# A change to a kernel

A Trainium2 kernel in raw Bass. Each change is traced through the code before it is run; then its result is given, and at the end why.

## The inputs

From the reference program:

~~~python
kernel_name = 'mk_cond_resid_d1_seqx_r4_ac04f9'
~~~

The reference program's inputs, by name, type and shape:

~~~text
x: float32 [32, 64, 1024]
cond_512: float32 [32, 128]
L0_cond_weights: float32 [4, 64, 64, 3]
L0_cond_biases: float32 [4, 64]
L0_cond_mod_w: float32 [4, 64, 128]
L0_cond_mod_b: float32 [4, 64]
~~~

## The kernel

This version passes the check below. Parts that the changes do not touch are left out, as marked.

~~~python
from contextlib import ExitStack
import concourse.bass as bass
from concourse import mybir
F32 = mybir.dt.float32
ACT = mybir.ActivationFunctionType
ALU = mybir.AluOpType
AX_X = mybir.AxisListType.X
P = 128
BLUR = (1, 3, 3, 1)
BLURS = (1, 6, 15, 20, 15, 6, 1)
V_A0, V_B0, V_E1, V_E2, V_D3, V_SB1, V_SB2, V_SQ1, NVEC = range(9)
W_S0, W_E1, W_ID, W_E2, W_A0, W_D3, W_C, NPV = range(8)
B_T, B_S, B_U, B_SS, NB = 0, 9, 13, 17, 19
def modulated_conv_kernel(nc, x, cond, weights, biases, mod_w, mod_b, out):
    B, C, L = x.shape
    LAYERS, _, _, K = weights.shape
    STYLE = cond.shape[1]
    QUADS = B // 4
    SCALE2 = 1.0 / (C * K * K)
    SCALE = float(SCALE2 ** 0.5)
    EPS = 1e-8
    BP = B + 2
    NR, NF, NH, NT = 5, 9, 7, 9
    EDGE = 4
    WXE, WX0, WY, WZ = EDGE + 5, EDGE + 3, EDGE + 2, EDGE + 1
    PADL = 4
    XW = L + 16
    ND, NI, NQ = 518, 258, 256
    LATE = 2
    NX, NO_T, NW = 4, 4, 2
    ctx = ExitStack()
    with ctx:
        def sb(name, shape, dt=F32):
            return ctx.enter_context(nc.sbuf_tensor(name, shape, dt))
        def ps(name, shape):
            return ctx.enter_context(nc.psum_tensor(name, shape, F32))
        def sem(name):
            return ctx.enter_context(nc.semaphore(name))
        def bufs(make, name, n, *a):
            return [make(f"{name}{s}", *a) for s in range(n)]
        ident = sb("ident", [P, P])
# ... lines 42 to 48 left out
        mbias, bias = biases2[:, 0], biases2[:, 1]
# ... lines 50 to 82 left out
        ze = sb("ze", [P, 2, B, WZ + 1])
# ... lines 84 to 86 left out
        oep = sb("oep", [P, B // 2, 2, EDGE])
        xin = bufs(sb, "xin", NX, [P, 2, XW])
        d_sb = bufs(sb, "d_sb", 2, [P, 2, 2, ND])
        dd_sb = sb("dd_sb", [P, 2, 2, 2, NI])
        dx_sb = bufs(sb, "dx_sb", 2, [P, 2, 2, NI])
        x3 = sb("x3", [P, 2, NI])
        A_sb = bufs(sb, "A_sb", 2, [P, 2, K, C])
        R_sb = bufs(sb, "R_sb", 2, [P, 2, NR, C])
        H_sb = sb("H_sb", [P, 2, NH, C])
        Tw = bufs(sb, "Tw", NW, [P, NB, 2, C])
        di_sb = sb("di_sb", [P, 2, C])
        t_sb = bufs(sb, "t_sb", 2, [P, 2, NQ])
        s_sb = sb("s_sb", [P, 2, NQ, 2])
        e_sb = sb("e_sb", [P, 2, 2, NQ, 2])
        ot = bufs(sb, "ot", NO_T, [P, 2, L])
        p_c = bufs(ps, "p_c", 2, [P, 2, 512])
        p_k = ps("p_k", [P, 2, 512])
        p_h = ps("p_h", [P, 2, 512])
        p_x, p_y = p_c
        padded = sem("padded")
        warm_made = sem("warm_made")
        zeroed = sem("zeroed")
        ident_made = sem("ident_made")
# ... lines 110 to 140 left out
        dx_made = sem("dx_made")
        x3_made = sem("x3_made")
        a2_done = sem("a2_done")
        bc2_done = sem("bc2_done")
        a13_done = sem("a13_done")
        bc1_done = sem("bc1_done")
        bc3_done = sem("bc3_done")
        t_made = sem("t_made")
        s_made = sem("s_made")
        e_made = sem("e_made")
        y02_made = sem("y02_made")
        y13_made = sem("y13_made")
        edge_put = sem("edge_put")
        edge_added = sem("edge_added")
        stored = bufs(sem, "stored", NO_T)
        def wait(eng, s, value):
            if value > 0:
                eng.wait_ge(s, value)
        def view(a, offset, dims):
            return bass.AP(a.tensor, a.offset + offset, [list(a.ap[0])] + [list(n) for n in dims])
        def col(v, n):
            return vec[:, v, n:n + 1]
        def pcol(v, n):
            return pvec[:, v, n:n + 1]
        def bank_bc1(q):
            return p_c[(q + 1) % 2] if q + 1 < QUADS else p_k
        def bank_bc3(q):
            return p_c[q % 2] if q + 1 < QUADS else p_h
        def add_ident(eng, q):
            wait(eng, T_ident, q)
            eng.tensor_tensor(di_sb[:], ident2[:].unsqueeze(1).to_broadcast([P, 2, C]),
                              pvec[:, W_ID, 2 * q:2 * q + 2].unsqueeze(2).to_broadcast([P, 2, C]), ALU.mult)\
                .then_inc(di_made, 1)
            eng.wait_ge(T_evac, 4 * (q + 1))
            eng.wait_ge(di_made, q + 1)
            w = Tw[q % NW][:, 4]
            eng.tensor_tensor(w, w, di_sb[:], ALU.add).then_inc(T_ident, 1)
        def sum_blocks(eng, q):
            w = Tw[q % NW]
            eng.wait_ge(T_ident, q + 1)
            eng.tensor_tensor(w[:, B_S:B_S + 4], w[:, 8:0:-2], w[:, 7:0:-2], ALU.add).then_inc(T_sums, 1)
            blk = 2 * C
            eng.wait_ge(T_sums, 3 * q + 1)
            eng.tensor_tensor(w[:, B_SS:B_SS + 2], w[:, B_S:B_S + 4:2], w[:, B_S + 1:B_S + 4:2], ALU.add).then_inc(T_sums, 1)
            a = w[:]
            eng.tensor_tensor(w[:, B_U:B_U + 4].rearrange("p (a b) j c -> p a b (j c)", b=2),
                              view(a, 8 * blk, ((-4 * blk, 2), (-blk, 2), (1, blk))),
                              view(a, 6 * blk, ((-4 * blk, 2), (-blk, 2), (1, blk))), ALU.add).then_inc(T_sums, 1)
        def make_dx(eng, q):
            eng.wait_ge(padded, NX)
            eng.wait_ge(x_loaded[q % NX], 32 * (q // NX + 1))
            wait(eng, bc2_done, q - 1)
            a = xin[q % NX][:]
            eng.tensor_tensor(dx_sb[q % 2][:], view(a, 1, ((XW, 2), (4, 2), (4, NI))),
                              view(a, 3, ((XW, 2), (0, 2), (4, NI))), ALU.subtract).then_inc(dx_made, 1)
        def store_sample(eng, q, i, j):
            eng.wait_ge(y02_made, 2 * q + i + 1)
            eng.wait_ge(y13_made, 2 * q + i + 1)
            eng.wait_ge(edge_put, q + 1)
            eng.dma_start(out[4 * q + 2 * j + i], ot[q % NO_T][j * C:(j + 1) * C, i]).then_inc(stored[q % NO_T], 16)
        block = ctx.enter_context(nc.Block())
        @block.gpsimd
        def _(pool):
            pool.memset(ident[:], 0.0).then_inc(zeroed, 1)
            pool.wait_ge(zeroed, 1)
            pool.affine_select(out=ident[:], in_=ident[:], compare_op=ALU.not_equal, fill=1.0, base=0,
                               pattern=[[-1, P]], channel_multiplier=1).then_inc(ident_made, 1)
            pool.wait_ge(ident_made, 1)
            pool.tensor_tensor(ident2[:], ident[:, 0:C], ident[:, C:P], ALU.add).then_inc(ident2_made, 1)
            for t in (z_st, xe, x0e, ye, ze, y_st):
                pool.memset(t[:], 0.0).then_inc(zeroed, 1)
            for j, v in enumerate(BLUR):
                pool.memset(coef[:, j], v / 4).then_inc(coef_made, 1)
            pool.wait_ge(zeroed, 7)
            pool.wait_ge(coef_made, len(BLUR))
            pool.wait_ge(made["a0"], 2)
            pool.wait_ge(copied["w2T"], 1)
# ... lines 218 to 229 left out
            for k in range(K):
                pool.tensor_tensor(prod[:, k], wn[:, 1, :, k].unsqueeze(1).to_broadcast([C, n, C]),
                                   coef[:].to_broadcast([C, n, C]), ALU.mult).then_inc(blur_step, 1)
            pool.wait_ge(T_sums, 3)
            for k in range(K):
                pool.wait_ge(blur_step, K + k)
                pool.tensor_tensor(y_st[0:C, k:k + n], y_st[0:C, k:k + n], prod[:, k], ALU.add).then_inc(blur_step, 1)
            pool.wait_ge(blur_step, 2 * K)
            pool.tensor_copy(y_st[C:P, 4:6], y_st[0:C, 2:4]).then_inc(made["y_st"], 1)
            pool.wait_ge(made["y_st"], 1)
            n_edge = [0]
            def edge_step(ins):
                n_edge[0] += 1
                ins.then_inc(edge_added, 1)
                pool.wait_ge(edge_added, n_edge[0])
            def add_offset(dst, v, width):
                rows = dst.shape[0]
                for side in range(2):
                    d = dst[:, side, :, 1 - side:1 - side + width]
                    edge_step(pool.tensor_tensor(d, d, vec[0:rows, v, 0:B].unsqueeze(2).to_broadcast([rows, B, width]),
                                                 ALU.add))
            def finish_x0():
                pool.wait_ge(made["e_read"], 2)
                add_offset(x0e[0:C], V_B0, WX0)
                pool.tensor_copy(x0e[C:P, :, :, 0:WX0], x0e[0:C, :, :, 1:WX0 + 1]).then_inc(made["x0e"], 1)
                pool.wait_ge(made["x0e"], 1)
            def finish_y():
                pool.wait_ge(made["e_read"], 4)
                add_offset(ye[:], V_SB1, WY)
                for rows, side, n in ((slice(0, C), 0, 1), (slice(C, P), 1, WY - 1)):
                    pool.tensor_tensor(ye[rows, side, :, n], ye[rows, side, :, n], vec[rows, V_SQ1, 0:B], ALU.add)\
                        .then_inc(made["ye"], 1)
                    pool.wait_ge(made["ye"], 2 if side else 1)
            def finish_z():
                pool.wait_ge(made["e_read"], 6)
                add_offset(ze[:], V_SB2, WZ)
                edge_step(pool.tensor_tensor(xe[:], xe[:], bias[0:C, 3:4].unsqueeze(1).unsqueeze(1)
                                             .to_broadcast([C, 2, B, WXE]), ALU.add))
            def finish_out():
                pool.wait_ge(made["e_read"], 8)
                for side in range(2):
                    d = oe[:, :, side, :]
                    first = 4 if side else 1
                    edge_step(pool.tensor_tensor(d, d, xe[:, side, :, first:first + EDGE], ALU.add))
                for h in range(2):
                    of = oe[:].rearrange("c (q j i) s e -> c q j (i s e)", j=2, i=2)[:, :, h]
                    pool.tensor_copy(oep[h * C:(h + 1) * C].rearrange("c (q i) s e -> c q (i s e)", i=2), of)\
                        .then_inc(made["oep"], 1)
            def put_edges(q):
                pool.wait_ge(made["oep"], 2)
                wait(pool, stored[q % NO_T], 32 * (q // NO_T))
                ends = view(ot[q % NO_T][:], 0, ((L, 2), (L - EDGE, 2), (1, EDGE)))
                pool.tensor_copy(ends, oep[:, 2 * q:2 * q + 2]).then_inc(edge_put, 1)
# ... lines 283 to 300 left out
        def _(sp):
            sp.dma_start(mwn[:], mod_w.rearrange("(t l) c s -> (l c) t s", t=2)).then_inc(mw_loaded, 16)
            sp.dma_start(wn[:], weights.rearrange("l o i k -> o l i k")).then_inc(w_loaded, 16)
            def load(q, j):
                wait(sp, x3_made, q - NX + 1)
                wait(sp, d_made, q - NX + 1)
                wait(sp, dx_made, q - NX + 1)
                b = 4 * q + 2 * j
                sp.dma_start(xin[q % NX][:, j, PADL:PADL + L], x[b:b + 2].rearrange("a c l -> (a c) l"))\
                    .then_inc(x_loaded[q % NX], 16)
            def store(q, j):
                sp.wait_ge(y02_made, 2 * q + 2)
                sp.wait_ge(y13_made, 2 * q + 2)
                sp.wait_ge(edge_put, q + 1)
                b = 4 * q + 2 * j
                sp.dma_start(out[b:b + 2].rearrange("i c l -> c i l"), ot[q % NO_T][j * C:(j + 1) * C])\
                    .then_inc(stored[q % NO_T], 16)
            for q in range(2):
                for j in range(2):
# ... lines 320 to 325 left out
            for q in range(QUADS):
                if q + 3 < QUADS:
                    sp.wait_ge(a2_done, q + 1)
                    for j in range(2):
                        load(q + 3, j)
# ... lines 331 to 335 left out
            for s in range(NO_T):
                n = len(range(s, QUADS, NO_T))
                sp.wait_ge(stored[s], 32 * n + (32 if s == (QUADS - 1) % NO_T else 0))
        @block.tensor
        def _(pe):
            def transposed(l, bank, c0):
                for k in range(K):
                    ins = pe.matmul(bank[0:C, c0 + k * C:c0 + (k + 1) * C], wn[:, l, :, k], ident[0:C, 0:C],
                                    start=True, stop=True)
                return ins
            def blurred_taps(even, odd, k):
                for h in range(2):
                    pe.matmul(even[h * C:(h + 1) * C, 0:5 * C], wn[:, 1, :, k], cid2[0:C, 2 - k:2 - k + 9:2, :],
                              start=(k == 0), stop=(k == K - 1), skip_group_check=True)
                    ins = pe.matmul(odd[h * C:(h + 1) * C, 0:4 * C], w1n[C:P, :, k], cid2[C:P, 3 - k:3 - k + 7:2, :],
                                    start=(k == 0), stop=(k == K - 1), skip_group_check=True)
                return ins
            def blurred_halves(l, bank, cid, n):
                for k in range(K):
                    for h in range(2):
                        b0 = 2 + h - k
                        ins = pe.matmul(bank[h * C:(h + 1) * C, 0:n * C], wn[:, l, :, k],
                                        cid[:, b0:b0 + 2 * n - 1:2, :], start=(k == 0), stop=(k == K - 1),
                                        skip_group_check=True)
                return ins
# ... lines 361 to 371 left out
            for h in range(2):
                ins = pe.matmul(p_h[h * C:(h + 1) * C, 1, 0:2 * LAYERS], bn[:], ident[0:2 * LAYERS, 0:2 * LAYERS],
                                start=True, stop=True)
            ins.then_inc(put["bias"], 1)
            pe.wait_ge(w_loaded, 16)
            pe.wait_ge(made["cid"], 1)
# ... lines 378 to 382 left out
            ins.then_inc(put["style"], 1)
            def sums_turned(half):
                pe.wait_ge(made["wsum"], 2 - half)
                for l in (2 * half, 2 * half + 1):
                    ins = pe.transpose(p_k[0:C, half, l * C:(l + 1) * C], wsum[:, l, :], ident[0:C, 0:C])
                ins.then_inc(put["wsumT"], 1)
# ... lines 389 to 391 left out
            for half in (1, 0):
                pe.wait_ge(copied["wsumT"], 2 - half)
                pe.wait_ge(made["style2"], 1)
                for l in (2 * half, 2 * half + 1):
                    ins = pe.matmul(p_k[0:C, half, 256 + l * B:256 + (l + 1) * B], wsumT[:, l], style2[:, l, :],
                                    start=True, stop=True)
                ins.then_inc(put["demod"], 1)
            blurred_taps(p_h[:, 0], p_y[:, 0], 2).then_inc(put["FT"], 1)
            for a in range(K):
                for h in range(2):
# ... lines 402 to 406 left out
            def compose_R(q, bank):
                pe.wait_ge(A_made, 2 * (q + 1))
                if q > 1:
                    pe.wait_ge(T_evac, 4 * q)
                for b in range(K):
                    for i in range(2):
                        for j in range(2):
                            rows = slice(j * C, (j + 1) * C)
                            ins = pe.matmul(bank[i * C:(i + 1) * C, j, b * C:(b + K) * C], V_st[rows, K - 1 - b, :],
                                            A_sb[q % 2][rows, i], start=(b == 0), stop=(b == K - 1),
                                            skip_group_check=True)
                ins.then_inc(R_done, 1)
            def compose_H(q):
                pe.wait_ge(R_evac, 2 * (q + 1))
                if q > 0:
                    pe.wait_ge(T_evac, 4 * q - 2)
                for f in range(NF):
                    par = f % 2
                    n = 3 - par
                    to = (f + par) // 2
                    for i in range(2):
                        rows = slice(i * C, (i + 1) * C)
                        for j in range(2):
                            ins = pe.matmul(p_k[j * C:(j + 1) * C, i, to * C:(to + n) * C], F_st[rows, f, :],
                                            R_sb[q % 2][rows, j, par::2], start=(f == 0), stop=(f == NF - 1),
                                            skip_group_check=True)
                ins.then_inc(H_done, 1)
            def compose_T(q):
                pe.wait_ge(H_evac, 2 * (q + 1))
                wait(pe, T_evac, 4 * q)
                if q == 0:
                    pe.wait_ge(copied["W0_st"], 2)
                    pe.wait_ge(R_evac, 4)
                if 2 <= q <= 3:
                    pe.wait_ge(made["e_read"], 2 * (q + 1))
                for k, first, n in ((2, 0, NH), (1, 1, NH), (0, 2, NH - 1)):
                    for i in range(2):
                        for j in range(2):
                            rows = slice(j * C, (j + 1) * C)
                            pe.matmul(p_h[i * C:(i + 1) * C, j, first * C:(first + n) * C], W0_st[rows, k, :],
                                      H_sb[rows, i, 0:n], start=(k == 2), stop=(k == 0), skip_group_check=True)
                for i in range(2):
                    for j in range(2):
                        rows = slice(j * C, (j + 1) * C)
                        ins = pe.matmul(p_k[i * C:(i + 1) * C, j, NH * C:(NH + 1) * C], W0_st[rows, 0, :],
                                        H_sb[rows, i, NH - 1], start=True, stop=True, skip_group_check=True)
                ins.then_inc(T_done, 1)
            def part(q, bank, blocks, moving):
                for n, blk in enumerate(blocks):
                    for i in range(2):
                        rows = slice(i * C, (i + 1) * C)
                        for j in range(2):
                            ins = pe.matmul(bank[j * C:(j + 1) * C, i], Tw[q % NW][rows, blk, j, :],
                                            moving(rows, j, n), start=(n == 0), stop=(n == len(blocks) - 1),
                                            skip_group_check=True)
                return ins
            def parity(bank, h):
                return bank[:, :, h::2]
            def half(bank, h):
                return bank[:, :, h * NQ:(h + 1) * NQ]
            def product_a2(q):
                bank = p_c[q % 2]
                pe.wait_ge(T_sums, 3 * q + 2)
                wait(pe, y02_made, 2 * q)
                pe.wait_ge(x3_made, q + 1)
                part(q, bank[:, :, 0:NQ], (B_SS, B_SS + 1, 0), lambda rows, j, n: x3[rows, j, n:n + NQ]).then_inc(a2_done, 1)
            def product_bc2(q):
                bank = p_c[(q + 1) % 2]
                pe.wait_ge(dx_made, q + 1)
                wait(pe, y13_made, 2 * q)
                a = dx_sb[q % 2]
                part(q, parity(bank, 0), (B_S, B_S + 2, 0), lambda rows, j, n: a[rows, j, 0, n:n + NQ])
                part(q, parity(bank, 1), (B_S + 1, B_S + 3), lambda rows, j, n: a[rows, j, 1, n:n + NQ]).then_inc(bc2_done, 1)
            def product_a13(q):
                bank = p_c[q % 2]
                pe.wait_ge(d_made, q + 1)
                pe.wait_ge(t_made, 2 * (q + 1))
                pe.wait_ge(T_sums, 3 * (q + 1))
                def odd(of):
                    return lambda rows, j, n: d_sb[q % 2][rows, j, of, 1 + 2 * n:1 + 2 * n + 2 * NQ - 1:2]
                part(q, half(bank, 0), (B_U, B_U + 2, 0), odd(0))
                part(q, half(bank, 1), (B_U + 1, B_U + 3), odd(1)).then_inc(a13_done, 1)
            def product_bc1(q):
                bank = bank_bc1(q)
                pe.wait_ge(dd_made, q + 1)
                if q + 1 < QUADS:
                    pe.wait_ge(s_made, 2 * (q + 1))
                part(q, parity(bank, 0), (8, 4, 0), lambda rows, j, n: dd_sb[rows, j, 0, 0, n:n + NQ])
                part(q, parity(bank, 1), (6, 2), lambda rows, j, n: dd_sb[rows, j, 0, 1, n:n + NQ]).then_inc(bc1_done, 1)
            def product_bc3(q):
                bank = bank_bc3(q)
                if q + 1 < QUADS:
                    pe.wait_ge(e_made, 4 * (q + 1))
                part(q, parity(bank, 0), (7, 3), lambda rows, j, n: dd_sb[rows, j, 1, 0, n:n + NQ])
                part(q, parity(bank, 1), (5, 1), lambda rows, j, n: dd_sb[rows, j, 1, 1, n:n + NQ]).then_inc(bc3_done, 1)
            p_e = p_h[:, 0]
            def edge_x0():
                pe.wait_ge(made["xse"], 2)
                pe.wait_ge(copied["w0T"], 1)
                for k in range(K):
                    for side in range(2):
                        ins = pe.matmul(p_y[side * C:(side + 1) * C, 0, 0:B * WX0], w0T[:, k, :],
                                        xse[:, side, :, k:k + WX0], start=(k == 0), stop=(k == K - 1),
                                        skip_group_check=True)
                ins.then_inc(put["x0e"], 1)
            def edge_y():
                pe.wait_ge(made["x0e"], 1)
                pe.wait_ge(made["y_st"], 1)
                pe.wait_ge(T_evac, 8)
                for k, rows in ((0, P), (2, C)):
                    c = 4 - 2 * k
                    ins = pe.matmul(p_e[:, 0:2 * B * WY], y_st[0:rows, c:c + 2, :].rearrange("p a c -> p (a c)"),
                                    x0e[0:rows, :, :, k:k + WY], start=(k == 0), stop=(k == 2))
                ins.then_inc(put["ye"], 1)
            def edge_z():
                pe.wait_ge(made["ye"], 2)
                for k in range(3):
                    ins = pe.matmul(p_e[:, 0:2 * B * WZ], z_st[:, k, :], ye[:, :, :, k:k + WZ],
                                    start=(k == 0), stop=(k == 2))
                ins.then_inc(put["ze"], 1)
            def edge_out():
                pe.wait_ge(edge_added, 6)
                pe.wait_ge(T_evac, 12)
                for k in range(3):
                    for side in range(2):
                        ins = pe.matmul(p_e[side * C:(side + 1) * C, 0:B * EDGE], o_st[:, k, :],
                                        ze[:, side, :, k:k + EDGE], start=(k == 0), stop=(k == 2),
                                        skip_group_check=True)
                ins.then_inc(put["oe"], 1)
# ... lines 536 to 538 left out
            pe.wait_ge(copied["F_st"], 2)
            pe.wait_ge(made["bias"], 1)
            compose_R(1, p_h)
            pe.wait_ge(made["vec"], 1)
# ... lines 543 to 559 left out
            for k in range(3):
                for h in range(2):
                    ins = pe.matmul(p_y[h * C:(h + 1) * C, 1, 0:B], o_st[:, k, :], zc[:], start=(k == 0),
                                    stop=(k == 2), skip_group_check=True)
            ins.then_inc(put["oc"], 1)
            for q in range(QUADS):
                product_a2(q)
                if 0 < q < QUADS - 1:
                    compose_H(q + 1)
                if q == 0:
                    pe.wait_ge(made["e_read"], 2)
                    pe.wait_ge(made["c"], 2)
                if q == 1:
                    edge_z()
                product_bc2(q)
                if q + 1 < QUADS:
                    compose_T(q + 1)
                product_a13(q)
                if q == 0:
                    edge_y()
                product_bc1(q)
                if q + 2 < QUADS:
                    compose_R(q + 2, p_k)
                if q == 1:
                    edge_out()
                product_bc3(q)
        @block.scalar
        def _(act):
            def copy(o, a, signal=act_step, scale=1.0):
                act.activation(o, a, ACT.Copy, scale=scale).then_inc(signal, 1)
            act.dma_start(cn[:], cond).then_inc(cond_loaded, 16)
            act.dma_start(w1n[C:P], weights[1]).then_inc(w1_loaded, 16)
# ... lines 592 to 595 left out
            def copy_taps(l, to, name):
                for h in range(2):
                    copy(to[h * C:(h + 1) * C], wn[:, l].rearrange("o i k -> o k i"), copied[name])
# ... lines 599 to 613 left out
            copy(G_mv[:], p_y[:, 1, 0:K * C].rearrange("p (a c) -> p a c", c=C), copied["G_mv"])
            def make_A(q):
                wait(act, R_done, q - 1)
                for i in range(2):
                    act.activation(A_sb[q % 2][:, i], G_mv[:], ACT.Copy, scale=pcol(W_E2, 2 * q + i)).then_inc(A_made, 1)
            def evac_R(q, bank):
                act.wait_ge(R_done, q + 1)
                wait(act, H_done, q - 1)
                for j in range(2):
                    act.activation(R_sb[q % 2][:, j], bank[:, j, 0:NR * C].rearrange("p (a c) -> p a c", c=C), ACT.Copy,
                                   scale=pcol(W_E1, 2 * q + j)).then_inc(R_evac, 1)
            def evac_H(q):
                act.wait_ge(H_done, q + 1)
                wait(act, T_done, q)
                for i in range(2):
                    act.activation(H_sb[:, i], p_k[:, i, 0:NH * C].rearrange("p (a c) -> p a c", c=C), ACT.Copy,
                                   scale=pcol(W_A0, 2 * q + i)).then_inc(H_evac, 1)
            def evac_T(q):
                act.wait_ge(T_done, q + 1)
                wait(act, bc3_done, q - NW + 1)
                for j in range(2):
                    act.activation(Tw[q % NW][:, 8, j], p_k[:, j, NH * C:(NH + 1) * C], ACT.Copy,
                                   scale=pcol(W_S0, 2 * q + j)).then_inc(T_evac, 1)
                for j in range(2):
                    act.activation(Tw[q % NW][:, 0:8, j], p_h[:, j, 0:8 * C].rearrange("p (a c) -> p a c", c=C), ACT.Copy,
                                   scale=pcol(W_S0, 2 * q + j)).then_inc(T_evac, 1)
            def make_x3(q):
                act.wait_ge(padded, NX)
                act.wait_ge(x_loaded[q % NX], 32 * (q // NX + 1))
                wait(act, a2_done, q)
                act.activation(x3[:], view(xin[q % NX][:], 3, ((XW, 2), (4, NI))), ACT.Copy).then_inc(x3_made, 1)
            def evac_t(q):
                act.wait_ge(a2_done, q + 1)
                wait(act, s_made, 2 * (q - 1))
                for i in range(2):
                    act.activation(t_sb[q % 2][:, i], p_c[q % 2][:, i, 0:NQ], ACT.Identity, bias=pcol(W_C, 2 * q + i),
                                   scale=pcol(W_D3, 2 * q + i)).then_inc(t_made, 1)
            act.wait_ge(made["e2"], 2)
            act.wait_ge(copied["G_mv"], 1)
            make_A(0)
            act.wait_ge(put["FT"], 1)
            copy(F_st[:, 0:NF:2], p_h[:, 0, 0:5 * C].rearrange("p (a c) -> p a c", c=C), copied["F_st"], 1.0 / 32)
            make_A(1)
            copy(F_st[:, 1:NF:2], p_y[:, 0, 0:4 * C].rearrange("p (a c) -> p a c", c=C), copied["F_st"], 1.0 / 32)
            act.wait_ge(made["e1"], 2)
            evac_R(0, p_k)
            act.wait_ge(put["w2T"], 1)
            copy(w2T[:], p_x[0:C, 0, 256:256 + 3 * C].rearrange("p (k c) -> p k c", c=C), copied["w2T"])
# ... lines 662 to 667 left out
            act.wait_ge(put["oT"], 1)
            copy(o_st[:], p_y[:, 1, 0:3 * C].rearrange("p (a c) -> p a c", c=C), copied["o_st"], 0.125)
            make_x3(0)
            act.wait_ge(made["s0"], 2)
            evac_T(0)
            make_A(2)
            evac_H(1)
            act.wait_ge(made["c"], 2)
            for q in range(QUADS):
                evac_t(q)
                if 0 < q < QUADS - 1:
                    evac_H(q + 1)
                if q + 1 < QUADS:
                    make_x3(q + 1)
                    evac_T(q + 1)
                if q + 2 < QUADS:
                    evac_R(q + 2, p_k)
                if q + 3 < QUADS:
                    make_A(q + 3)
            for i in range(2):
                store_sample(act, QUADS - 1, i, 1)
        @block.vector
        def _(dve):
            n_step = [0]
            n_made = {}
            last = [None]
            def step(ins, name=None):
                if name:
                    ins.then_inc(made[name], 1)
                    n_made[name] = n_made.get(name, 0) + 1
                    last[0] = (made[name], n_made[name])
                else:
                    n_step[0] += 1
                    ins.then_inc(dve_step, 1)
                    last[0] = (dve_step, n_step[0])
            def then():
                dve.wait_ge(*last[0])
            def tt(o, a, b, op, name=None):
                step(dve.tensor_tensor(o, a, b, op), name)
            def ts(o, a, s1, s2=None, op0=ALU.mult, op1=ALU.bypass, name=None):
                if s2 is None:
                    step(dve.tensor_scalar(o, a, s1, None, op0), name)
                else:
                    step(dve.tensor_scalar(o, a, s1, s2, op0, op1), name)
            def stt(o, a, s1, b, op0, op1, name=None):
                step(dve.scalar_tensor_tensor(out=o, in0=a, scalar=s1, in1=b, op0=op0, op1=op1), name)
# ... lines 714 to 727 left out
            for of in (slice(2, 4), slice(0, 2)):
# ... lines 729 to 731 left out
                if of.start == 2:
                    dve.wait_ge(put["bias"], 1)
                    ts(biases2[:].rearrange("p j l -> p (j l)"), p_h[:, 1, 0:2 * LAYERS], 1.0, name="bias")
            halves = [slice(h * C, (h + 1) * C) for h in range(2)]
            def gi(a, h):
                return a[:, h::2]
            def gj(a, h):
                return a.rearrange("p (q j i) -> p q j i", j=2, i=2)[:, :, h]
            def pgi(v, h):
                return pvec[halves[h], v]
            def pgj(v, h):
                return pvec[halves[h], v].rearrange("p (q i) -> p q i", i=2)
            dve.wait_ge(put["style"], 1)
            dve.wait_ge(made["bias"], 1)
            for h, rows in enumerate(halves):
                tt(style[rows], p_x[0:C, 1, 0:LAYERS * B].rearrange("p (l b) -> p l b", b=B),
# ... lines 748 to 760 left out
            def demodulation(l0, l1):
                of = slice(l0, l1)
                step(dve.reciprocal(dr[:, of], dq[:, of]))
                then()
                tt(da[:, of], dr[:, of], dt_[:, of], ALU.mult)
                then()
                stt(da[:, of], da[:, of], -0.5 * SCALE, dr[:, of], ALU.mult, ALU.mult)
                then()
                stt(dm[:, of], da[:, of], 1.5 * SCALE, dr[:, of], ALU.add, ALU.mult)
                then()
            def make_d(q):
                dve.wait_ge(padded, NX)
                dve.wait_ge(x_loaded[q % NX], 32 * (q // NX + 1))
                wait(dve, a13_done, q - 1)
                wait(dve, dd_made, q - 1)
                a = xin[q % NX][:]
                dve.tensor_tensor(d_sb[q % 2][:], view(a, 0, ((XW, 2), (2, 2), (2, ND))),
                                  view(a, 1, ((XW, 2), (0, 2), (2, ND))), ALU.subtract).then_inc(d_made, 1)
            def make_dd(q):
                dve.wait_ge(d_made, q + 1)
                wait(dve, bc3_done, q)
                a = d_sb[q % 2][:]
                dve.tensor_tensor(dd_sb[:].rearrange("p j t s n -> p (j t) s n"), view(a, 0, ((ND, 4), (2, 2), (2, NI))),
                                  view(a, 1, ((ND, 4), (0, 2), (2, NI))), ALU.subtract).then_inc(dd_made, 1)
            def make_s(q):
                dve.wait_ge(bc2_done, q + 1)
                wait(dve, e_made, 4 * q)
                for i in range(2):
                    dve.wait_ge(t_made, 2 * q + i + 1)
                    dve.scalar_tensor_tensor(out=s_sb[:, i], in0=p_c[(q + 1) % 2][:, i].rearrange("p (n h) -> p n h", h=2),
                                             scalar=pcol(W_D3, 2 * q + i),
                                             in1=t_sb[q % 2][:, i].unsqueeze(2).to_broadcast([P, NQ, 2]),
                                             op0=ALU.mult, op1=ALU.add).then_inc(s_made, 1)
            def make_e(q):
                dve.wait_ge(a13_done, q + 1)
                wait(dve, y13_made, 2 * q)
                for i in range(2):
                    dve.wait_ge(s_made, 2 * q + i + 1)
                    for w in range(2):
                        dve.scalar_tensor_tensor(out=e_sb[:, i, w],
                                                 in0=p_c[q % 2][:, i, w * NQ:(w + 1) * NQ].unsqueeze(2)
                                                 .to_broadcast([P, NQ, 2]),
                                                 scalar=pcol(W_D3, 2 * q + i), in1=s_sb[:, i],
                                                 op0=ALU.mult, op1=ALU.add).then_inc(e_made, 1)
            def finish(q, par, bank, done, signal):
                dve.wait_ge(done, q + 1)
                wait(dve, stored[q % NO_T], 32 * (q // NO_T))
                n = 2 * NQ - 4
                for i in range(2):
                    dve.wait_ge(e_made, 4 * q + 2 * i + par + 1)
                    dve.scalar_tensor_tensor(out=ot[q % NO_T][:, i, 4 + par:4 + par + 2 * n - 1:2], in0=bank[:, i, 2:2 + n],
                                             scalar=pcol(W_D3, 2 * q + i),
                                             in1=e_sb[:, i, par].rearrange("p n h -> p (n h)")[:, 2:2 + n],
                                             op0=ALU.mult, op1=ALU.add).then_inc(signal, 1)
            def scale_edge(stage, p_stage, dst, scale, width):
                rows = dst.shape[0]
                dve.wait_ge(put[stage], 1)
                for side in range(2):
                    tt(dst[:, side, :, 1 - side:1 - side + width], p_stage(side, width),
                       vec[0:rows, scale, 0:B].unsqueeze(2).to_broadcast([rows, B, width]), ALU.mult, "e_read")
            def one_after_the_other(side, width):
                return p_h[:, 0, side * B * width:(side + 1) * B * width].rearrange("p (b n) -> p b n", n=width)
            def one_below_the_other(bank):
                return lambda side, width: bank[side * C:(side + 1) * C, 0, 0:B * width]\
                    .rearrange("p (b n) -> p b n", n=width)
            def edge_out():
                dve.wait_ge(put["oe"], 1)
                for side in range(2):
                    tt(oe[:, :, side, :], one_below_the_other(p_h)(side, EDGE),
                       vec[0:C, V_D3, 0:B].unsqueeze(2).to_broadcast([C, B, EDGE]), ALU.mult, "e_read")
# ... lines 831 to 870 left out
            dve.wait_ge(zeroed, 7)
            scale_edge("x0e", one_below_the_other(p_y), x0e[0:C], V_A0, WX0)
            dve.wait_ge(made["d3"], 2)
            dve.wait_ge(put["oc"], 1)
            for h, rows in enumerate(halves):
                tt(pgj(W_C, h), gj(p_y[rows, 1, 0:B], h), pgj(W_D3, h), ALU.mult)
            then()
            for h, rows in enumerate(halves):
                ts(pvec[rows, W_C], pvec[rows, W_C], bias[rows, 3:4], None, ALU.add, name="c")
            make_d(0)
            for q in range(QUADS):
                make_s(q)
                if q == 0:
                    make_dd(0)
                elif q + 1 < QUADS:
                    make_d(q + 1)
                make_e(q)
                if q == 0:
                    scale_edge("ye", one_after_the_other, ye[:], V_E1, WY)
                finish(q, 0, bank_bc1(q), bc1_done, y02_made)
                if q == 1:
                    edge_out()
                finish(q, 1, bank_bc3(q), bc3_done, y13_made)
                if q == 0:
                    make_d(1)
                if q + 1 < QUADS:
                    make_dd(q + 1)
                if q == 0:
                    scale_edge("ze", one_after_the_other, ze[:], V_E2, WZ)
_INS = ["x", "cond_512", "L0_cond_weights", "L0_cond_biases", "L0_cond_mod_w", "L0_cond_mod_b"]
def kernel(**inputs):
    import numpy as _np
    import concourse.bacc as _bacc
    from concourse import mybir as _mybir
    from concourse.bass_utils import run_bass_kernel_spmd as _run
    nc = _bacc.Bacc("TRN2", target_bir_lowering=False, num_devices=1)
    arrays, args = {}, []
    for name in _INS:
        a = _np.ascontiguousarray(inputs[name])
        arrays[f"in_{name}_dram"] = a
        args.append(nc.dram_tensor(f"in_{name}_dram", a.shape, _mybir.dt.from_np(a.dtype), kind="ExternalInput").ap())
    shape = inputs["x"].shape
    args.append(nc.dram_tensor("out_0_dram", shape, _mybir.dt.float32, kind="ExternalOutput").ap())
    modulated_conv_kernel(nc, *args)
    r = _run(nc, [arrays], core_ids=[0])
    return r.results[0]["out_0_dram"]
~~~

## The check

Each version is built for the chip and then run in the instruction-level simulator with its race detector on. The run must end, and the outputs must be finite and agree with the reference within bounds. A version can fail by a data race, a semaphore race, a deadlock, NaN or inf, wrong values, a read of memory that it has not written, or a refusal by the build. The simulator fills memory that was never written with NaN and refuses most reads of bytes that still belong to an earlier tile.

## Change 1, to the kernel above

~~~diff
--- before.py
+++ after.py
@@ -95,9 +95,8 @@
         H_sb = sb("H_sb", [P, 2, NH, C])
         Tw = bufs(sb, "Tw", NW, [P, NB, 2, C])
         di_sb = sb("di_sb", [P, 2, C])
-        t_sb = bufs(sb, "t_sb", 2, [P, 2, NQ])
+        t_sb = sb("t_sb", [P, 2, NQ])
         s_sb = sb("s_sb", [P, 2, NQ, 2])
-        e_sb = sb("e_sb", [P, 2, 2, NQ, 2])
         ot = bufs(sb, "ot", NO_T, [P, 2, L])
         p_c = bufs(ps, "p_c", 2, [P, 2, 512])
         p_k = ps("p_k", [P, 2, 512])
@@ -147,7 +146,9 @@
         bc3_done = sem("bc3_done")
         t_made = sem("t_made")
         s_made = sem("s_made")
-        e_made = sem("e_made")
+        seeded = sem("seeded")
+        e1_made = sem("e1_made")
+        e3_made = sem("e3_made")
         y02_made = sem("y02_made")
         y13_made = sem("y13_made")
         edge_put = sem("edge_put")
@@ -162,10 +163,9 @@
             return vec[:, v, n:n + 1]
         def pcol(v, n):
             return pvec[:, v, n:n + 1]
-        def bank_bc1(q):
-            return p_c[(q + 1) % 2] if q + 1 < QUADS else p_k
-        def bank_bc3(q):
-            return p_c[q % 2] if q + 1 < QUADS else p_h
+        p_a, p_b = p_c
+        def bank_a2(q):
+            return p_b if q + 1 < QUADS else p_k
         def add_ident(eng, q):
             wait(eng, T_ident, q)
             eng.tensor_tensor(di_sb[:], ident2[:].unsqueeze(1).to_broadcast([P, 2, C]),
@@ -451,13 +451,13 @@
                         ins = pe.matmul(p_k[i * C:(i + 1) * C, j, NH * C:(NH + 1) * C], W0_st[rows, 0, :],
                                         H_sb[rows, i, NH - 1], start=True, stop=True, skip_group_check=True)
                 ins.then_inc(T_done, 1)
-            def part(q, bank, blocks, moving):
+            def part(q, bank, blocks, moving, first=True):
                 for n, blk in enumerate(blocks):
                     for i in range(2):
                         rows = slice(i * C, (i + 1) * C)
                         for j in range(2):
                             ins = pe.matmul(bank[j * C:(j + 1) * C, i], Tw[q % NW][rows, blk, j, :],
-                                            moving(rows, j, n), start=(n == 0), stop=(n == len(blocks) - 1),
+                                            moving(rows, j, n), start=(first and n == 0), stop=(n == len(blocks) - 1),
                                             skip_group_check=True)
                 return ins
             def parity(bank, h):
@@ -465,40 +465,40 @@
             def half(bank, h):
                 return bank[:, :, h * NQ:(h + 1) * NQ]
             def product_a2(q):
-                bank = p_c[q % 2]
                 pe.wait_ge(T_sums, 3 * q + 2)
                 wait(pe, y02_made, 2 * q)
                 pe.wait_ge(x3_made, q + 1)
-                part(q, bank[:, :, 0:NQ], (B_SS, B_SS + 1, 0), lambda rows, j, n: x3[rows, j, n:n + NQ]).then_inc(a2_done, 1)
+                part(q, bank_a2(q)[:, :, 0:NQ], (B_SS, B_SS + 1, 0), lambda rows, j, n: x3[rows, j, n:n + NQ])\
+                    .then_inc(a2_done, 1)
             def product_bc2(q):
-                bank = p_c[(q + 1) % 2]
                 pe.wait_ge(dx_made, q + 1)
-                wait(pe, y13_made, 2 * q)
+                if q == 0:
+                    pe.wait_ge(t_made, 2)
+                elif q + 1 < QUADS:
+                    pe.wait_ge(seeded, 2 * q)
                 a = dx_sb[q % 2]
-                part(q, parity(bank, 0), (B_S, B_S + 2, 0), lambda rows, j, n: a[rows, j, 0, n:n + NQ])
-                part(q, parity(bank, 1), (B_S + 1, B_S + 3), lambda rows, j, n: a[rows, j, 1, n:n + NQ]).then_inc(bc2_done, 1)
+                part(q, parity(p_b, 0), (B_S, B_S + 2, 0), lambda rows, j, n: a[rows, j, 0, n:n + NQ])
+                part(q, parity(p_b, 1), (B_S + 1, B_S + 3), lambda rows, j, n: a[rows, j, 1, n:n + NQ], first=False)\
+                    .then_inc(bc2_done, 1)
             def product_a13(q):
-                bank = p_c[q % 2]
                 pe.wait_ge(d_made, q + 1)
-                pe.wait_ge(t_made, 2 * (q + 1))
+                wait(pe, seeded, 2 * q)
                 pe.wait_ge(T_sums, 3 * (q + 1))
                 def odd(of):
                     return lambda rows, j, n: d_sb[q % 2][rows, j, of, 1 + 2 * n:1 + 2 * n + 2 * NQ - 1:2]
-                part(q, half(bank, 0), (B_U, B_U + 2, 0), odd(0))
-                part(q, half(bank, 1), (B_U + 1, B_U + 3), odd(1)).then_inc(a13_done, 1)
+                part(q, half(p_a, 0), (B_U, B_U + 2, 0), odd(0), first=(q == 0))
+                part(q, half(p_a, 1), (B_U + 1, B_U + 3), odd(1), first=False).then_inc(a13_done, 1)
             def product_bc1(q):
-                bank = bank_bc1(q)
                 pe.wait_ge(dd_made, q + 1)
-                if q + 1 < QUADS:
-                    pe.wait_ge(s_made, 2 * (q + 1))
-                part(q, parity(bank, 0), (8, 4, 0), lambda rows, j, n: dd_sb[rows, j, 0, 0, n:n + NQ])
-                part(q, parity(bank, 1), (6, 2), lambda rows, j, n: dd_sb[rows, j, 0, 1, n:n + NQ]).then_inc(bc1_done, 1)
+                pe.wait_ge(e1_made, q + 1)
+                part(q, parity(p_b, 0), (8, 4, 0), lambda rows, j, n: dd_sb[rows, j, 0, 0, n:n + NQ], first=False)
+                part(q, parity(p_b, 1), (6, 2), lambda rows, j, n: dd_sb[rows, j, 0, 1, n:n + NQ], first=False)\
+                    .then_inc(bc1_done, 1)
             def product_bc3(q):
-                bank = bank_bc3(q)
-                if q + 1 < QUADS:
-                    pe.wait_ge(e_made, 4 * (q + 1))
-                part(q, parity(bank, 0), (7, 3), lambda rows, j, n: dd_sb[rows, j, 1, 0, n:n + NQ])
-                part(q, parity(bank, 1), (5, 1), lambda rows, j, n: dd_sb[rows, j, 1, 1, n:n + NQ]).then_inc(bc3_done, 1)
+                pe.wait_ge(e3_made, q + 1)
+                part(q, parity(p_a, 0), (7, 3), lambda rows, j, n: dd_sb[rows, j, 1, 0, n:n + NQ], first=False)
+                part(q, parity(p_a, 1), (5, 1), lambda rows, j, n: dd_sb[rows, j, 1, 1, n:n + NQ], first=False)\
+                    .then_inc(bc3_done, 1)
             p_e = p_h[:, 0]
             def edge_x0():
                 pe.wait_ge(made["xse"], 2)
@@ -572,12 +572,12 @@
                 if q == 1:
                     edge_z()
                 product_bc2(q)
+                product_a13(q)
                 if q + 1 < QUADS:
                     compose_T(q + 1)
-                product_a13(q)
+                product_bc1(q)
                 if q == 0:
                     edge_y()
-                product_bc1(q)
                 if q + 2 < QUADS:
                     compose_R(q + 2, p_k)
                 if q == 1:
@@ -642,12 +642,26 @@
                 act.wait_ge(x_loaded[q % NX], 32 * (q // NX + 1))
                 wait(act, a2_done, q)
                 act.activation(x3[:], view(xin[q % NX][:], 3, ((XW, 2), (4, NI))), ACT.Copy).then_inc(x3_made, 1)
-            def evac_t(q):
+            def seed(q):
                 act.wait_ge(a2_done, q + 1)
-                wait(act, s_made, 2 * (q - 1))
+                if q == 0:
+                    act.activation(t_sb[:], p_b[:, :, 0:NQ], ACT.Copy).then_inc(t_made, 2)
+                else:
+                    for i in range(2):
+                        act.activation(p_a[:, i].rearrange("p (w n) -> p w n", w=2),
+                                       bank_a2(q)[:, i, 0:NQ].unsqueeze(1).to_broadcast([P, 2, NQ]), ACT.Copy).then_inc(seeded, 1)
+            def evac_s(q):
+                act.wait_ge(bc2_done, q + 1)
+                wait(act, e3_made, q)
                 for i in range(2):
-                    act.activation(t_sb[q % 2][:, i], p_c[q % 2][:, i, 0:NQ], ACT.Identity, bias=pcol(W_C, 2 * q + i),
-                                   scale=pcol(W_D3, 2 * q + i)).then_inc(t_made, 1)
+                    act.activation(s_sb[:, i].rearrange("p n h -> p (n h)"), p_b[:, i], ACT.Copy).then_inc(s_made, 1)
+            def finish(q, par, bank, done, signal, samples=range(2)):
+                act.wait_ge(done, q + 1)
+                wait(act, stored[q % NO_T], 32 * (q // NO_T))
+                n = 2 * NQ - 4
+                for i in samples:
+                    act.activation(ot[q % NO_T][:, i, 4 + par:4 + par + 2 * n - 1:2], bank[:, i, 2:2 + n], ACT.Identity,
+                                   bias=pcol(W_C, 2 * q + i), scale=pcol(W_D3, 2 * q + i)).then_inc(signal, 1)
             act.wait_ge(made["e2"], 2)
             act.wait_ge(copied["G_mv"], 1)
             make_A(0)
@@ -674,16 +688,22 @@
             evac_H(1)
             act.wait_ge(made["c"], 2)
             for q in range(QUADS):
-                evac_t(q)
+                if q > 0:
+                    finish(q - 1, 1, p_a, bc3_done, y13_made)
+                seed(q)
+                if q + 3 < QUADS:
+                    make_A(q + 3)
                 if 0 < q < QUADS - 1:
                     evac_H(q + 1)
+                if q > 0:
+                    evac_s(q)
                 if q + 1 < QUADS:
                     make_x3(q + 1)
                     evac_T(q + 1)
+                finish(q, 0, p_b, bc1_done, y02_made)
                 if q + 2 < QUADS:
                     evac_R(q + 2, p_k)
-                if q + 3 < QUADS:
-                    make_A(q + 3)
+            finish(QUADS - 1, 1, p_a, bc3_done, y13_made, samples=(0,))
             for i in range(2):
                 store_sample(act, QUADS - 1, i, 1)
         @block.vector
@@ -782,36 +802,24 @@
                 a = d_sb[q % 2][:]
                 dve.tensor_tensor(dd_sb[:].rearrange("p j t s n -> p (j t) s n"), view(a, 0, ((ND, 4), (2, 2), (2, NI))),
                                   view(a, 1, ((ND, 4), (0, 2), (2, NI))), ALU.subtract).then_inc(dd_made, 1)
-            def make_s(q):
-                dve.wait_ge(bc2_done, q + 1)
-                wait(dve, e_made, 4 * q)
+            def add_t():
+                dve.wait_ge(bc2_done, 1)
+                dve.wait_ge(t_made, 2)
                 for i in range(2):
-                    dve.wait_ge(t_made, 2 * q + i + 1)
-                    dve.scalar_tensor_tensor(out=s_sb[:, i], in0=p_c[(q + 1) % 2][:, i].rearrange("p (n h) -> p n h", h=2),
-                                             scalar=pcol(W_D3, 2 * q + i),
-                                             in1=t_sb[q % 2][:, i].unsqueeze(2).to_broadcast([P, NQ, 2]),
-                                             op0=ALU.mult, op1=ALU.add).then_inc(s_made, 1)
-            def make_e(q):
+                    dve.tensor_tensor(s_sb[:, i], p_b[:, i].rearrange("p (n h) -> p n h", h=2),
+                                      t_sb[:, i].unsqueeze(2).to_broadcast([P, NQ, 2]), ALU.add).then_inc(s_made, 1)
+            def make_e(q, w, bank, signal):
                 dve.wait_ge(a13_done, q + 1)
-                wait(dve, y13_made, 2 * q)
-                for i in range(2):
-                    dve.wait_ge(s_made, 2 * q + i + 1)
-                    for w in range(2):
-                        dve.scalar_tensor_tensor(out=e_sb[:, i, w],
-                                                 in0=p_c[q % 2][:, i, w * NQ:(w + 1) * NQ].unsqueeze(2)
-                                                 .to_broadcast([P, NQ, 2]),
-                                                 scalar=pcol(W_D3, 2 * q + i), in1=s_sb[:, i],
-                                                 op0=ALU.mult, op1=ALU.add).then_inc(e_made, 1)
-            def finish(q, par, bank, done, signal):
-                dve.wait_ge(done, q + 1)
-                wait(dve, stored[q % NO_T], 32 * (q // NO_T))
-                n = 2 * NQ - 4
-                for i in range(2):
-                    dve.wait_ge(e_made, 4 * q + 2 * i + par + 1)
-                    dve.scalar_tensor_tensor(out=ot[q % NO_T][:, i, 4 + par:4 + par + 2 * n - 1:2], in0=bank[:, i, 2:2 + n],
-                                             scalar=pcol(W_D3, 2 * q + i),
-                                             in1=e_sb[:, i, par].rearrange("p n h -> p (n h)")[:, 2:2 + n],
-                                             op0=ALU.mult, op1=ALU.add).then_inc(signal, 1)
+                dve.wait_ge(s_made, 2 * (q + 1))
+                dve.tensor_tensor(bank[:].rearrange("p i (n h) -> p i n h", h=2),
+                                  p_a[:, :, w * NQ:(w + 1) * NQ].unsqueeze(3).to_broadcast([P, 2, NQ, 2]),
+                                  s_sb[:], ALU.add).then_inc(signal, 1)
+            def last_finish():
+                dve.wait_ge(bc3_done, QUADS)
+                q, n = QUADS - 1, 2 * NQ - 4
+                dve.wait_ge(stored[q % NO_T], 32 * (q // NO_T))
+                dve.tensor_scalar(ot[q % NO_T][:, 1, 5:5 + 2 * n - 1:2], p_a[:, 1, 2:2 + n], pcol(W_D3, 2 * q + 1),
+                                  pcol(W_C, 2 * q + 1), ALU.mult, ALU.add).then_inc(y13_made, 1)
             def scale_edge(stage, p_stage, dst, scale, width):
                 rows = dst.shape[0]
                 dve.wait_ge(put[stage], 1)
@@ -878,25 +886,22 @@
             for h, rows in enumerate(halves):
                 ts(pvec[rows, W_C], pvec[rows, W_C], bias[rows, 3:4], None, ALU.add, name="c")
             make_d(0)
+            add_t()
+            make_dd(0)
             for q in range(QUADS):
-                make_s(q)
-                if q == 0:
-                    make_dd(0)
-                elif q + 1 < QUADS:
+                if q > 0:
+                    make_dd(q)
+                if q == 1:
+                    scale_edge("ze", one_after_the_other, ze[:], V_E2, WZ)
+                if q + 1 < QUADS:
                     make_d(q + 1)
-                make_e(q)
+                make_e(q, 0, p_b, e1_made)
+                make_e(q, 1, p_a, e3_made)
                 if q == 0:
                     scale_edge("ye", one_after_the_other, ye[:], V_E1, WY)
-                finish(q, 0, bank_bc1(q), bc1_done, y02_made)
                 if q == 1:
                     edge_out()
-                finish(q, 1, bank_bc3(q), bc3_done, y13_made)
-                if q == 0:
-                    make_d(1)
-                if q + 1 < QUADS:
-                    make_dd(q + 1)
-                if q == 0:
-                    scale_edge("ze", one_after_the_other, ze[:], V_E2, WZ)
+            last_finish()
 _INS = ["x", "cond_512", "L0_cond_weights", "L0_cond_biases", "L0_cond_mod_w", "L0_cond_mod_b"]
 def kernel(**inputs):
     import numpy as _np
~~~

### Trace

1. The hunks, in order.
- Buffers: `t_sb` becomes one buffer and `e_sb` goes away.
- Semaphores: `e_made` is replaced by `seeded`, `e1_made`, `e3_made`.
- Banks: `p_a, p_b = p_c` and `bank_a2` replace `bank_bc1` and `bank_bc3`. `p_x, p_y = p_c` stays, so p_a is p_x and p_b is p_y.
- `part` gains `first`, which drives `start`.
- PE products: a2 goes to p_b (p_k for the last q), bc2 to p_b, a13 to p_a, bc1 onto p_b, bc3 onto p_a. The waits change with them.
- PE loop: a13 moves before compose_T, and edge_y after bc1.
- ACT: `evac_t` is replaced by `seed`, `evac_s`, `finish`. The loop is reordered and make_A moves up.
- DVE: make_s, make_e and finish are replaced by `add_t`, an in-PSUM `make_e`, and `last_finish`. The loop is reordered.

2. Sizes: `n = 2 * NQ - 4` = 508, so L is 1024. C is 64 and K is 3. Four quads fit the guards on 2 <= q <= 3. Each p_c tensor is [P, 2, 512] fp32, which is two 2 KiB banks. SBUF shrinks, so space is not a concern.

3. Accumulation bits. a13(0) half 0 runs with `first=(q == 0)`, so its first matmul clears the whole bank per quadrant. Half 1 with start False finds clear bits and overwrites, setting them. After that all 512 columns of p_a have their bits set. For q = 1, `seed` writes p_a from ACT. The Trainium skill's PSUM page says engine writes leave the bits alone and that a matmul without the first flag accumulates where the bit is set. So a13(1) adds to the seed.
In bc2, parity 0 clears the bank and parity 1 overwrites clear bits, leaving all bits set for bc1. The arithmetic holds.

4. Is `make_e(q, 1, p_a, e3_made)` safe in place? Output position k reads position 256 + k//2 in the same bank. That is at least k for every k up to 511, so an ascending stream reads each source before overwriting it. One input is PSUM and one SBUF, and the output is fp32, so the operands are legal.

5. PE, first trip, by hand. Just before the loop stands the oc group:
`pe.matmul(p_y[h * C:(h + 1) * C, 1, 0:B], o_st[:, k, :], zc[:], ...)`, then `ins.then_inc(put["oc"], 1)`.
Next is product_a2(0). Its destination is `bank_a2(0)` = p_b = p_y, `[:, :, 0:NQ]`, that is all 128 partitions, both banks, columns 0 to 255. This covers `p_y[:, 1, 0:B]`.
Its waits are `T_sums` >= 2, `x3_made` >= 1, and y02_made at 0, which is skipped. In the earlier version a2(0) went to p_c[0], which is p_x.

6. Who reads p_y's edge values? DVE does: `scale_edge("x0e", one_below_the_other(p_y), ...)` reads `p_y[..., 0, 0:B * 7]`, then after `dve.wait_ge(put["oc"], 1)` comes `tt(pgj(W_C, h), gj(p_y[rows, 1, 0:B], h), ...)`. Their completions are told to PE by `made["e_read"]` >= 2 and `made["c"]` >= 2. PE waits on both under `if q == 0`, after product_a2(q) and before product_bc2. Those waits guarded p_y when bc2(0) was its first loop writer. Now a2(0) writes p_y ahead of them.

7. Could T_sums or x3_made imply the reads by another route? x3_made reaches 1 from ACT's `make_x3(0)`, which precedes `act.wait_ge(made["c"], 2)` and waits only on padded and x_loaded; an earlier ACT wait would have to name something after the oc read, and those printed that do, made["c"] first, come later.
T_sums reaches 3 before `pool.tensor_copy(y_st[C:P, 4:6], ...)`, since Pool stops at `pool.wait_ge(T_sums, 3)`. The call sites of sum_blocks(0) are among left-out lines. If DVE issues it, it stands before the printed lines from `dve.wait_ge(zeroed, 7)` on, for none of those calls it. If Pool issues it, it precedes that wait.
Its inputs are T_ident and T_evac from ACT's evac_T(0), gated by made["s0"], again ahead of ACT's wait on c. The printed DVE steps after the oc read signal `c`, then d_made and later ones; none feeds T_sums 2 or x3_made 1.

8. So DVE's read of `p_y[rows, 1, 0:B]` starts only after put["oc"], and PE's next instruction group rewrites those bytes with nothing waiting for the read. It is a write after read across engines, in the same bank and quadrant, so also a PSUM collision by the skill's PSUM page. The x0e read of bank 0 is exposed in the same way. If PE wins, W_C takes wrong numbers too.

9. The rest of the loop. bc2(0) waits t_made 2, so t_sb's copy is out first. bc1(q) waits e1_made, and bc3(q) waits e3_made. a2(q) waits y02_made 2q, so finish(q-1, 0) has left p_b. a2(3) goes to p_k after compose_T(3) was evacuated, since T_sums follows T_evac. bc2(3) needs no seeded wait because a2(3) did not use p_b. seed(q) follows finish(q-1, 1) on ACT, which is strict FIFO, and bc3_done is met.

10. Deadlock: compose_T(2) waits e_read 6. DVE's ze scaling at q = 1 follows make_dd(1), which needs bc3_done 1, issued in PE trip 0. edge_z needs made["ye"], raised by Pool's finish_y after DVE's ye scaling at q = 0. compose_T(3) waits e_read 8, and DVE's edge_out at q = 1 waits PE's edge_out in trip 1. No cycle appears in printed lines.

11. The tail. y13_made is now incremented for the last quad by ACT (`samples=(0,)`) and by DVE (`last_finish`). `store_sample(act, QUADS - 1, 0, 1)` waits y13_made >= 7, which DVE's increment alone can meet while ACT's write of sample 0 may be in flight. That is a semaphore race, met at the end of the run.

12. Weighing: the p_y overwrite stands at the start of the main loop, with no ordering edge in any schedule, so it should be met first. The y13_made ambiguity ranks second. Left-out lines could hardly order a read that follows put["oc"]. The forecast is a data race on p_y between PE's a2(0) and DVE's reads.

Verdict before the run: it fails with a data race (chance of passing: 6 in 100).

### Result

The version failed with a data race.

~~~text
PsumBankConflict: PSUM bank conflict (core 0): DVE READ(p_c1) and the earlier PE WRITE(p_c1) both use PSUM bank 2, partitions 0-31, and nothing orders them: the earlier instruction is PE instruction #186 and engine DVE is only synchronized with PE instructions through #175.
Prior Instruction I-591 :  PE Matmult out=[dt.float32@p_c1_set:[[1024, 64], [1, 256]]] in=[dt.float32@x3_set+1:[[516, 64], [1, 256]], dt.float32@Tw0_set+2304:[[2432, 64], [1, 64]]] start_tensor_calc=False stop_tensor_calc=False tile_size=(64, 64) tile_position=(0, 0) 
Current Instruction I-2268 : DVE TensorTensor wait:S[put_x0e]>=1 out=[dt.float32@x0e_set+1:[[512, 64], [8, 32], [1, 7]]] in=[dt.float32@p_c1_set:[[1024, 64], [1, 224]], dt.float32@vec_set:[[272, 64], [1, 32], [0, 7]]] op=AluOpType.mult  update:S[made_e_read]++1
~~~

## Trying a fix

Step 8's exposed x0e read is I-2268; PE #186 (I-591) is product_a2(0) writing p_c1, that is p_y, block 18. The e_read and c waits must precede product_a2(0). Step 11's y13_made slip is mended too: the DVE increment must follow ACT's.

~~~diff
--- before.py
+++ after.py
@@ -564,10 +564,10 @@
             ins.then_inc(put["oc"], 1)
             for q in range(QUADS):
+                if q == 0:
+                    pe.wait_ge(made["e_read"], 2)
+                    pe.wait_ge(made["c"], 2)
                 product_a2(q)
                 if 0 < q < QUADS - 1:
                     compose_H(q + 1)
-                if q == 0:
-                    pe.wait_ge(made["e_read"], 2)
-                    pe.wait_ge(made["c"], 2)
                 if q == 1:
                     edge_z()
@@ -817,4 +817,5 @@
             def last_finish():
                 dve.wait_ge(bc3_done, QUADS)
+                dve.wait_ge(y13_made, 2 * QUADS - 1)
                 q, n = QUADS - 1, 2 * NQ - 4
                 dve.wait_ge(stored[q % NO_T], 32 * (q // NO_T))
~~~

With the waits ahead of product_a2(0), both DVE reads of p_y are finished before PE overwrites it. The new wait in last_finish makes count 7 mean ACT's sample 0. Neither printed wait closes a cycle: c needs only put["x0e"], put["oc"] and earlier work, and ACT's sample 0 needs only bc3_done. Pool's left-out order, tuned to the old schedule, is the main remaining risk; the banks and counts otherwise agree. Chance of passing: 84 in 100.

The patched version failed with a data race.

~~~text
RaceCondition: Single-core race (core 0)
WRITE(p_c0) without proper synchronization with prior op READ(p_c0) which is DVE instruction #89, but this WRITE is only synchronized with DVE instructions through #86.
Prior Instruction I-2291 : DVE TensorTensor wait:S[s_made]>=2 out=[dt.float32@p_c1_set:[[1024, 128], [1, 1024]]] in=[dt.float32@p_c0_set:[[1024, 128], [512, 2], [1, 256], [0, 2]], dt.float32@s_sb_set:[[1024, 128], [1, 1024]]] op=AluOpType.add  update:S[e1_made]++1
Current Instruction I-2294 : DVE TensorTensor wait:S[s_made]>=2 out=[dt.float32@p_c0_set:[[1024, 128], [1, 1024]]] in=[dt.float32@p_c0_set+256:[[1024, 128], [512, 2], [1, 256], [0, 2]], dt.float32@s_sb_set:[[1024, 128], [1, 1024]]] op=AluOpType.add  update:S[e3_made]++1
~~~

### A second try, on top of the first

The first fault is gone: the run reaches the loop body and shows one that it hid. At q = 0, I-2291 is make_e(0, 0, p_b, e1_made), DVE #89, which reads columns 0 to 255 of both banks of p_c0, that is p_a. I-2294 is make_e(0, 1, p_a, e3_made), which overwrites all of p_a. Both wait only for a13_done and s_made, which reach back to add_t, DVE #86; DVE's own issue order is not taken as completion. The change set this off by writing e into p_a. The second call has to wait for e1_made at q + 1, which the first already signals. The same slip stands on ACT: finish(q - 1, 1) reads p_a and seed(q) overwrites it, waiting only for a2_done. There y13_made at 2 * q supplies the edge.

~~~diff
--- before.py
+++ after.py
@@ -645,4 +645,5 @@
             def seed(q):
                 act.wait_ge(a2_done, q + 1)
+                wait(act, y13_made, 2 * q)
                 if q == 0:
                     act.activation(t_sb[:], p_b[:, :, 0:NQ], ACT.Copy).then_inc(t_made, 2)
@@ -812,4 +813,6 @@
                 dve.wait_ge(a13_done, q + 1)
                 dve.wait_ge(s_made, 2 * (q + 1))
+                if w:
+                    dve.wait_ge(e1_made, q + 1)
                 dve.tensor_tensor(bank[:].rearrange("p i (n h) -> p i n h", h=2),
                                   p_a[:, :, w * NQ:(w + 1) * NQ].unsqueeze(3).to_broadcast([P, 2, NQ, 2]),
~~~

Both new waits name increments of instructions issued earlier on the same engine, so neither can close a cycle, and each orders the read of p_a before its overwrite. The counts fit: one e1_made per quad, two y13_made per quad. The in-engine reuses of d_sb, dd_sb and s_sb already have waits. What remains is the in-place operand of make_e, left-out Pool order and the values, none of them run to the end yet. Chance of passing: 83 in 100.

The patched version passed the check.

The run confirms the three added waits and the moved pair together, with all eight quads run to the end in the simulator; the version was not run on a chip. The patch cures both faults. The y13_made waits in `seed` and `last_finish` were not tested alone. Given up are product_a2(0)'s overlap with the p_y reads, and that of DVE's last write with ACT's sample 0. The concern over Pool's left-out order was a guess. Two statements of the first try are wrong: with eight quads "count 7" is count 15, and ACT's sample 0 does not need only bc3_done, since `finish` also waits there for `stored[3]` at 32, which quad 3's stores supply.

## Why change 1 failed

Two engines that use one PSUM bank and quadrant need an ordering between them: the first message and the PSUM page both rest on that. In the passing kernel a2(0) used p_c[0] = p_x, and the e_read and c waits preceded bc2(0), the first loop writer of p_y. A run on the chip can go wrong too: the page gives an error and wrong reads for a collision, and a2(0) also overwrites unread edge values.

The second fault has its rule in the second message: a write over bytes that an earlier DVE instruction reads must be ordered after that instruction's completion, by a wait or an explicit drain, since issue order is not counted. No run shows whether a chip would go wrong at this second fault. Before the change make_e wrote e_sb, not the bank that it read, and `wait(dve, y13_made, 2 * q)` guarded its reuse.

The trace in hindsight. Steps 5 to 8 decided the first fault. Step 8 argues from the oc read of p_y's bank 1; the pair that the message prints has the x0e read of bank 0, which that step names second.

False: step 2, "Four quads fit the guards". The message shows B = 32 (vec row 272 = 8 x 34, and 32 in the read), so QUADS = 8. Hence step 9, "a2(3) goes to p_k" and "bc2(3) needs no seeded wait", should name q = 7. Step 11, "waits y13_made >= 7", should be 15, with 14 from earlier quads. Its ambiguity stands in the code, and the wait in last_finish removes it, though no run reported it.

Step 4 weighed one make_e call against itself and passed over the earlier call's read of the same bank, which the second run reported. Step 9 closed `seed` after `finish` on FIFO order alone; the patched version adds `wait(act, y13_made, 2 * q)`, and whether the check would have asked for it was not run separately. Step 7 leaned on left-out call sites of sum_blocks; the message confirms that nothing ordered the pair.

To carry over. When products are moved to another PSUM bank, look for other names of that bank and their last readers, and check that the waits guarding those reads still come before the new first writer. Where a result now goes back into the bank it is read from, look for earlier reads on the same engine too.
